# A change to a kernel

A Trainium2 kernel in Tile. Each change is traced through the code before it is run; then its result is given, and at the end why.

## The inputs

From the reference program:

~~~python
kernel_name = 'mk_xattn_seq_d4_seqx_r8_d997e7'
~~~

The reference program's inputs, by name, type and shape:

~~~text
x: float32 [32, 64, 256]
ctx_2048: float32 [32, 64, 256]
mask_BxS2_ik0: int32 [32, 64]
mask_1x1xSxS2_fc1: float32 [1, 1, 64, 64]
mask_Bx1xSxS2_ff1: float32 [32, 1, 64, 64]
mask_BxS2_bf1: bool [32, 64]
L0_xattn_q_w: float32 [256, 256]
L0_xattn_q_b: float32 [256]
L0_xattn_kv_w: float32 [256, 512]
L0_xattn_kv_b: float32 [512]
L0_xattn_out_w: float32 [256, 256]
L0_xattn_out_b: float32 [256]
L0_xattn_postnorm_w: float32 [256]
L0_xattn_mlp_w1: float32 [256, 1024]
L0_xattn_mlp_b1: float32 [1024]
L0_xattn_mlp_w2: float32 [1024, 256]
L0_xattn_mlp_b2: float32 [256]
L1_xattn_ln1_w: float32 [256]
L1_xattn_ln1_b: float32 [256]
L1_xattn_ln2_w: float32 [256]
L1_xattn_ln2_b: float32 [256]
L1_xattn_maa_x: float32 [256]
L1_xattn_maa_w: float32 [256]
L1_xattn_maa_k: float32 [256]
L1_xattn_maa_v: float32 [256]
L1_xattn_maa_r: float32 [256]
L1_xattn_maa_g: float32 [256]
L1_xattn_maa_w1: float32 [256, 160]
L1_xattn_maa_w2: float32 [5, 32, 256]
L1_xattn_time_decay: float32 [256]
L1_xattn_decay_w1: float32 [256, 64]
L1_xattn_decay_w2: float32 [64, 256]
L1_xattn_faaaa: float32 [32, 8, 1]
L1_xattn_Wr: float32 [256, 256]
L1_xattn_Wk: float32 [256, 256]
L1_xattn_Wv: float32 [256, 256]
L1_xattn_Wg: float32 [256, 256]
L1_xattn_Wo: float32 [256, 256]
L1_xattn_gn_w: float32 [256]
L1_xattn_gn_b: float32 [256]
L1_xattn_fmaa_k: float32 [256]
L1_xattn_fmaa_r: float32 [256]
L1_xattn_fWk: float32 [256, 256]
L1_xattn_fWr: float32 [256, 256]
L1_xattn_fWv: float32 [256, 256]
L2_xattn_ln1_s: float32 [256]
L2_xattn_ln1_b: float32 [256]
L2_xattn_w_qkv: float32 [256, 768]
L2_xattn_b_qkv: float32 [768]
L2_xattn_w_ao: float32 [256, 256]
L2_xattn_b_ao: float32 [256]
L2_xattn_ln2_s: float32 [256]
L2_xattn_ln2_b: float32 [256]
L2_xattn_w_q: float32 [256, 256]
L2_xattn_b_q: float32 [256]
L2_xattn_w_kv: float32 [256, 512]
L2_xattn_b_kv: float32 [512]
L2_xattn_w_co: float32 [256, 256]
L2_xattn_b_co: float32 [256]
L2_xattn_ln3_s: float32 [256]
L2_xattn_ln3_b: float32 [256]
L2_xattn_w1: float32 [256, 1024]
L2_xattn_b1: float32 [1024]
L2_xattn_w2: float32 [1024, 256]
L2_xattn_b2: float32 [256]
L3_xattn_Wq: float32 [256, 256]
L3_xattn_Wk: float32 [256, 256]
L3_xattn_Wv: float32 [256, 256]
L3_xattn_Wo: float32 [256, 256]
L3_xattn_ln_gamma: float32 [256]
L3_xattn_ln_beta: float32 [256]
L3_xattn_gate: float32 [1]
~~~

## The kernel

This version passes the check below. Parts that the changes do not touch are left out, as marked.

~~~python
from contextlib import ExitStack
import concourse.bass as bass
import concourse.tile as tile
from concourse import mybir
from concourse._compat import with_exitstack
from concourse.masks import make_identity
F32 = mybir.dt.float32
F32R = mybir.dt.float32r
BF16 = mybir.dt.bfloat16
AF = mybir.ActivationFunctionType
ALU = mybir.AluOpType
AX = mybir.AxisListType
PSUM = bass.MemoryType.PSUM
DRAM = bass.MemoryType.DRAM
P = 128
B, S, D = 32, 64, 256
NC = D // P
GB = 4
NG = B // GB
W_BUFS = 34
STAGES = 1
NL = 4
AHEAD = 0
AEV = 1
SLOTS = (13, 13, 13, 13)
STAGGER = 4
MIX = 2
OF3 = 2
PREF = 1
BANKS = (2, 2, 2, 2)
GT = GB * S
TT = GT // P
NH, DH = 16, 16
NP = NH // 2
DFF = 1024
NF = DFF // P
HS = 8
BIG = 1.0e30
T_ROW = [2 * (t % 4) + t // 4 for t in range(HS)]
VECS = [
# ... lines 41 to 47 left out
ROWS = ["l0_ob", "l0_b2", "l2_aob", "l2_cob", "l2_b2"]
VI = {n: i for i, n in enumerate(VECS)}
RI = {n: i for i, n in enumerate(ROWS)}
ENGINES = ("PE", "DVE", "Activation", "Pool", "SP")
LATENCY = {"PE": 40, "DVE": 34, "Activation": 33, "Pool": 34}
TO = {"PE": 20, "Pool": 48}
OVERLAP = {"DVE": 82, "Activation": 107, "Pool": 60}
TABLES = {"Exp": {0}, "Tanh": {0, 1}, "Gelu_apprx_tanh": {1}, "Sqrt": {2}}
ITEM = {"bfloat16": 2, "uint8": 1}
# ... lines 57 to 59 left out
        self.engine = str(ins.engine).split(".")[-1]
# ... lines 61 to 210 left out
    def buffers(n):
        t = 0.0
        need = defaultdict(list)
        for name in opens.get(n, ()):
            need[group[name]].append(turn[name])
        for key, turns in need.items():
            if min(turns) != begun[key] or len(free_at[key]) < len(turns):
                return None
            t = max(t, sorted(free_at[key])[len(turns) - 1])
        return t
# ... lines 221 to 252 left out
        op = ops[n]
        e = op.engine
        ready[e].discard(n)
        order.append(op.ins)
        for name in opens.get(n, ()):
            key = group[name]
            free_at[key].remove(min(free_at[key]))
            begun[key] += 1
        if op.queue == "DMA":
            free[e] = s + op.ns
            dma = max(dma, s + 1500) + op.bytes / 230
            end = max(s + 2150, dma)
        elif e == "PE":
            for c in op.cells:
                cell[c] = s + op.ns
            shape, issued, loaded, end = op.shape, s, s + op.load, s + op.ns + 165
        else:
            if op.table:
                table = op.table & table or op.table
            end = (max(s, lock) if op.lock else s) + op.ns
            if op.lock:
                lock = end
            free[e] = end
        for k in op.succs:
            waits[k] -= 1
            to = ops[k].engine
            if n in ops[k].behind:
                at[k] = max(at[k], s)
            elif not (e == to == "PE"):
                at[k] = max(at[k], end + (60 if op.queue == "DMA" else LATENCY[e] + TO.get(to, 0)))
            if not waits[k]:
                ready[to].add(k)
        for name in {a[0] for a in op.access}:
            if name in group:
                over[name] = max(over[name], end)
                left[name] -= 1
                if not left[name]:
                    free_at[group[name]].append(over[name] + 60)
    return order
def order_instructions(tc, groups):
    order = list_schedule(trace_graph(tc, groups))
    follows = mybir.DependencyInfo(mybir.DependencyClass.NoSync, mybir.DependencyReason.DATA)
    for a, b in zip(order, order[1:]):
        tc.add_manual_dep(b, a.name, follows, reason="order")
GROUPS = {}
class Lane:
    def __init__(self, ctx, tc, n):
        self.work = ctx.enter_context(tc.tile_pool(name=f"work{n}", bufs=1))
        self.small = ctx.enter_context(tc.tile_pool(name=f"small{n}", bufs=2))
        self.ps = ctx.enter_context(tc.tile_pool(name=f"ps{n}", bufs=1, space=PSUM))
        self.hbm = ctx.enter_context(tc.tile_pool(name=f"hbm{n}", bufs=1, space=DRAM))
        self.n = n
        self.uid = 0
    def _tile(self, pool, shape, tag, bufs, dt):
        self.uid += 1
        kw = {} if bufs is None else {"bufs": bufs}
        name = f"{tag}_{self.n}_{self.uid}"
        space = {id(self.ps): "PSUM", id(self.hbm): "DRAM"}.get(id(pool), "SBUF")
        GROUPS[name] = space, (id(pool), tag), bufs or (2 if pool is self.small else 1)
        return pool.tile(shape, dt, tag=tag, name=name, **kw)
    def s(self, dt=F32):
        return self._tile(self.work, [P, 2 * GB * (S + 1)], "s", SLOTS[self.n], dt)
    def d(self, dt=F32):
        return self.s(dt)[:, :512]
    def tmp(self, shape, tag, dt=F32, bufs=None):
        return self._tile(self.small, shape, tag, bufs, dt)
    def dram(self, shape):
        return self._tile(self.hbm, shape, "vd", None, F32)
    def bank(self, tag):
        return self._tile(self.ps, [P, 512], "bank", BANKS[self.n], F32)
@with_exitstack
def kernel_body(ctx: ExitStack, tc: tile.TileContext, a: dict, out: bass.AP):
    nc = tc.nc
    const = ctx.enter_context(tc.tile_pool(name="const", bufs=1))
    wpool = ctx.enter_context(tc.tile_pool(name="weights", bufs=1))
    lanes = [Lane(ctx, tc, n) for n in range(NL)]
    PAIRS = ""
    uid = [0]
    GROUPS.clear()
    hbm = ctx.enter_context(tc.tile_pool(name="hbm", bufs=1, space=DRAM))
    def mk(pool, shape, tag, bufs=None, dt=F32):
        uid[0] += 1
        kw = {} if bufs is None else {"bufs": bufs}
        name = f"{tag}_{uid[0]}"
        space = bass.MemoryType.DRAM if pool is hbm else bass.MemoryType.SB
        GROUPS[name] = space, (id(pool), tag), bufs or 1
        return pool.tile(shape, dt, tag=tag, name=name, **kw)
    def token_major(dram, g):
        rows = dram.rearrange("b s d -> (b s) d")
        return rows[g * GT : (g + 1) * GT, :].rearrange("(i p) d -> p i d", p=P)
    ident = mk(const, [P, P], "ident")
    make_identity(nc, ident)
    eps5 = mk(const, [P, 1], "eps5")
    nc.gpsimd.memset(eps5, 1e-5)
    neghalf = mk(const, [P, TT], "neghalf")
    nc.gpsimd.memset(neghalf, -0.5)
    c01 = mk(const, [P, NC, 2, B], "c01")
    s0T = mk(const, [P, NC, HS, B], "s0T")
    xd = [mk(hbm, [GT, D], f"xd{g}") for g in range(NG)]
    cxd = [mk(hbm, [2, P, NC, GT], f"cxd{g}") for g in range(NG)]
    def load_x(L, g):
        x = tok2(L.s())
        nc.sync.dma_start(out=x, in_=xd[g].rearrange("(i p) d -> p i d", p=P))
        return x
    def store_x(x, g):
        nc.sync.dma_start(out=xd[g].rearrange("(i p) d -> p i d", p=P), in_=x)
    def tok2(t):
        return t[:, :512].rearrange("p (i d) -> p i d", d=D)
    def feat2(t):
        return t[:, :512].rearrange("p (c t) -> p c t", c=NC)
    done = [0] * 4
    ended = [0] * 4
    idle = list(range(1, NL)) or [0]
    def stage():
        if sum(done) == 1:
            idle.append(idle.pop(0))
            return tok2(lanes[idle[-1]].d())
        return mk(wpool, [P, NC, D], "stage", STAGES)
    def load_plain(name, row0=0, col0=0, into=None):
        w = mk(wpool, [P, NC, D], "w", W_BUFS) if into is None else into
        nc.sync.dma_start(
            out=w,
            in_=a[name][row0 : row0 + D, col0 : col0 + D].rearrange("(c p) n -> p c n", p=P),
        )
        return w
    def load_w(name, row0=0, col0=0):
        w = load_plain(name, row0, col0, stage())
        hi, lo = (mk(wpool, [P, NC, D], "w", W_BUFS, F32R) for _ in range(2))
        nc.scalar.copy(hi, w)
        nc.vector.tensor_tensor(lo, w, hi.bitcast(F32), ALU.subtract)
        return hi, lo
    def split(L, src, eng=None):
        hi, lo = (feat2(L.s(F32R)) for _ in range(2))
        nc.scalar.copy(hi, src)
        (eng or nc.vector).tensor_tensor(lo, src, hi.bitcast(F32), ALU.subtract)
        return hi, lo
    def matmul(out, lhsT, rhs, start, stop):
        (lf, l), (rf, r) = lhsT, rhs
        if not isinstance(l, tuple):
            nc.tensor.matmul(out, lhsT=lf(l), rhs=rf(r), start=start, stop=stop)
            return
        for n, (u, v) in enumerate(((0, 0), (0, 1), (1, 0))):
            nc.tensor.matmul(
                out, lhsT=lf(l[u]), rhs=rf(r[v]), start=start and n == 0, stop=stop and n == 2
            )
    ones_j = mk(const, [P, 2, 2, DH], "ones_j")
    ones_bd = mk(const, [P, 2, DH], "ones_bd")
    nc.gpsimd.memset(ones_j, 0.0)
    nc.gpsimd.memset(ones_bd, 0.0)
    for j in range(2):
        nc.gpsimd.memset(ones_j[:, j, j, :], 1.0)
        nc.gpsimd.memset(ones_bd[j * S : (j + 1) * S, j, :], 1.0)
    ones_j = ones_j.rearrange("p i j d -> p i (j d)")
    ones_bd = ones_bd.rearrange("p j d -> p (j d)")
    vecs = mk(const, [P, len(VECS), NC], "vecs")
    nc.scalar.dma_start(out=vecs, in_=a["vecs"].rearrange("p (v c) -> p v c", c=NC))
    ind = mk(const, [P, 2], "ind")
    nc.scalar.dma_start(out=ind, in_=a["ind"])
    par = mk(const, [P, 2], "par")
    nc.scalar.dma_start(out=par, in_=a["par"])
    half_bf = mk(const, [2, P], "half_bf", dt=BF16)
    halfT = mk(const, [2, P], "halfT")
    nc.scalar.dma_start(out=halfT, in_=a["half"].rearrange("p j -> j p"))
    nc.vector.tensor_copy(half_bf, halfT)
    def vec(name, c):
        return vecs[:, VI[name], c : c + 1]
    def chunk8(name, oc):
        return vecs[:, VI[name] + oc // NC, oc % NC : oc % NC + 1]
    rows = {}
    rows_d = mk(hbm, [len(ROWS), D], "rows_d")
    def load_row(name, src=a["rows"]):
        rows[name] = mk(const, [P, D], "row", 3)
        nc.sync.dma_start(out=rows[name], in_=src[RI[name], :].partition_broadcast(P))
        return rows[name]
    def row(name, n):
        return rows[name].unsqueeze(1).to_broadcast([P, n, D])
    def transpose_tokens(L, src, evac):
        ps = feat2(L.bank("T"))
        for c in range(NC):
            for i in range(TT):
                nc.tensor.transpose(
                    ps[:, c, i * P : (i + 1) * P], src[:, i, c * P : (c + 1) * P], ident
                )
        evac(ps)
    def each(fn):
        def evac(ps):
            for c in range(NC):
                fn(c, ps[:, c, :])
        return evac
    def rsqrt(dst, src, scale, eps, n):
        nc.gpsimd.tensor_scalar(dst, src, scale, eps, ALU.mult, ALU.add)
        nc.gpsimd.tensor_tensor(dst, dst, neghalf[:, :n], ALU.pow)
    def layernorm_T(L, src, eps, w, b, pair=True):
        st = L.tmp([P, TT, 6], "bnst")
        mv = L.tmp([P, TT, 2], "bnmv")
        for i in range(TT):
            nc.vector.bn_stats(st[:, i, :], src[:, i, :])
            nc.vector.bn_aggr(mv[:, i, :], st[:, i, :])
        rstd = L.tmp([P, TT], "rstd")
        rsqrt(rstd, mv[:, :, 1], 1.0, eps, TT)
        xn = tok2(L.s())
        for i in range(TT):
            nc.vector.tensor_scalar(
                xn[:, i, :], src[:, i, :], mv[:, i, 0:1], rstd[:, i : i + 1],
                ALU.subtract, ALU.mult,
            )
        t = feat2(L.s())
        transpose_tokens(
            L, xn,
            each(lambda c, ps: nc.scalar.activation(
                t[:, c, :], ps, AF.Identity, bias=vec(b, c), scale=vec(w, c)
            )),
        )
        return split(L, t) if pair else t
    def project_T(L, w, src, evac):
        ps = feat2(L.bank("A"))
        for oc in range(NC):
            for kc in range(NC):
                matmul(
                    ps[:, oc, :],
                    (lambda m: m[:, kc, oc * P : (oc + 1) * P], w),
                    (lambda m: m[:, kc, :], src),
                    start=kc == 0,
                    stop=kc == NC - 1,
                )
        evac(ps)
    def project(L, srcs, ws, evac):
        ps = tok2(L.bank("A"))
        n = len(srcs) * NC
        for i in range(TT):
            for kc in range(n):
                matmul(
                    ps[:, i, :],
                    (lambda m: m[:, kc % NC, i, :], srcs[kc // NC]),
                    (lambda m: m[:, kc % NC, :], ws[kc // NC]),
                    start=kc == 0,
                    stop=kc == n - 1,
                )
        evac(ps)
    def by_tile(pair):
        if not isinstance(pair, tuple):
            return pair.rearrange("p c (i t) -> p c i t", i=TT)
        return tuple(m.rearrange("p c (i t) -> p c i t", i=TT) for m in pair)
    def msplit(L, src, k):
        return split(L, src) if k in PAIRS else src
    def mload(k, *args, **kw):
        return load_w(*args, **kw) if k in PAIRS else load_plain(*args, **kw)
    def queries(L, w, src, bias):
        q = [feat2(L.s()) for _ in range(2)]
        def evac(ps):
            for u in range(2):
                on = par[:, u : u + 1]
                if bias is None:
                    nc.scalar.activation(q[u], ps, AF.Copy, scale=on)
                else:
                    for c in range(NC):
                        nc.scalar.activation(
                            q[u][:, c, :], ps[:, c, :], AF.Identity, bias=bias[:, c, u : u + 1],
                            scale=on,
                        )
        project_T(L, w, src, evac)
        return lambda r, c, seq: q[r % 2][half_rows(r), c, seq * S : (seq + 1) * S]
    def half_rows(r):
        return slice(64 * (r // 2), 64 * (r // 2) + 64)
    def masked_bias(name, mask):
        t = mk(const, [P, NC, 2], "bias_" + name)
        for c in range(NC):
            nc.vector.tensor_scalar(t[:, c, :], mask, vec(name, c), None, ALU.mult)
        return t
    def bd_keys(dst, src, c, bias):
        for j in range(2):
            if bias is None:
                nc.scalar.activation(dst(j), src, AF.Copy, scale=ind[:, j : j + 1])
            else:
                nc.scalar.activation(
                    dst(j), src, AF.Identity, bias=bias[:, c, j : j + 1], scale=ind[:, j : j + 1]
                )
    def keys64(L, w, src, bias):
        k = [L.d().rearrange("p (b j s) -> p b j s", b=GB, j=2) for _ in range(NC)]
        project_T(
            L, w, src,
            each(lambda c, ps: bd_keys(
                lambda j: k[c][:, :, j, :], ps.rearrange("p (b s) -> p b s", s=S), c, bias
            )),
        )
        return lambda r, c, seq: k[c][half_rows(r), seq].rearrange("p j s -> p (j s)")
    def values64(L, w, src):
        v = [L.d().rearrange("p (i g e) -> p i g e", g=NP, e=32) for _ in range(2)]
        for b in range(2):
            nc.gpsimd.memset(v[b], 0.0)
        def evac(ps):
            for b in range(2):
                for j in range(2):
                    nc.scalar.copy(
                        v[b][64 * j : 64 * j + 64, :, :, 16 * j : 16 * j + 16],
                        ps[64 * b : 64 * b + 64].rearrange("p i (g j d) -> p i g j d", j=2, d=DH)[
                            :, :, :, j
                        ],
                    )
        project(L, [by_tile(src)], [w], evac)
        return v
    def softmax_unit(L, s, n, scale, in_place=False):
        sv = s.rearrange("p (m n) -> p m n", n=n)
        m = 512 // n
        mx = L.tmp([P, m], "mx")
        nc.vector.tensor_reduce(mx, sv, AX.X, ALU.max)
        d = s if in_place else L.d()
        nc.vector.tensor_tensor(
            d.rearrange("p (m n) -> p m n", n=n), sv,
            mx.unsqueeze(2).to_broadcast([P, m, n]), ALU.subtract,
        )
        pt = L.bank("T")
        for i in range(4):
            nc.tensor.transpose(pt[:, i * P : (i + 1) * P], d[:, i * P : (i + 1) * P], ident)
        e = L.d()
        nc.scalar.activation(e, pt, AF.Exp, scale=scale)
        return e
    def reciprocals(L, sums, n):
        b = n // 32
        t = L.d()[:, :n]
        nc.vector.transpose(t, sums)
        once = L.tmp([P, 16, 2], "once", bufs=1)[:, :b]
        nc.vector.reciprocal(once, t.rearrange("p (b j d) -> p b j d", j=2, d=DH)[:, :, :, 0])
        rec = L.d()[:, :n]
        nc.vector.transpose(
            rec.rearrange("p (b j d) -> p b j d", j=2, d=DH),
            once.unsqueeze(3).to_broadcast([P, b, 2, DH]),
        )
        return rec
    def split_outputs(L, out):
        pair = msplit(L, out, "o")
        if not isinstance(pair, tuple):
            return pair.rearrange("p i (c t) -> p c i t", c=NC)
        return tuple(m.rearrange("p i (c t) -> p c i t", c=NC) for m in pair)
    def attention64(L, q, k, v, scale, masked):
        def scores(r):
            sc = L.bank("A")
            begun = masked(sc, False)
            for i in range(2):
                for c in range(NC):
                    for b in range(2):
                        seq = 2 * i + b
                        o = (i * NC + c) * P
                        nc.tensor.matmul(
                            sc[64 * b : 64 * b + 64, o : o + P],
                            lhsT=q(r, c, seq), rhs=k(r, c, seq),
                            start=not begun,
                            stop=not begun or (i, c) == (1, NC - 1),
                        )
            return sc
        es = []
        sc = scores(0)
        for r in range(4):
            m, own = masked(sc, True), sc
            sc = scores(r + 1) if r < 3 else None
            es.append(softmax_unit(L, m, S, scale, m is not own))
            yield
        out = L.s()[:, :512].rearrange("p (i n) -> p i n", i=TT)
        sums = L.bank("A")
        for r in range(4):
            nc.tensor.matmul(
                sums[32 * r : 32 * r + 32, :], lhsT=ones_bd, rhs=es[r], start=True, stop=True
            )
        rec = reciprocals(L, sums, 512)
        pv = L.bank("A")
        for i in range(TT):
            for c in range(NC):
                for b in range(2):
                    n = i * D + (c * 2 + b) * S
                    for r in range(4):
                        nc.tensor.matmul(
                            pv[32 * r : 32 * r + 32, n : n + S],
                            lhsT=v[b][:, i, 4 * c + r, :], rhs=es[r][:, n : n + S],
                            start=True, stop=True,
                        )
        nc.vector.tensor_tensor(out.rearrange("p i n -> p (i n)"), pv, rec, ALU.mult)
        yield
        return split_outputs(L, out)
    def mlp(L, nT, w1, b1, w2, evac):
        hs = []
        for o, w in enumerate(w1):
            h = feat2(L.d())
            project_T(
                L, w, nT,
                each(lambda c, ps: nc.scalar.activation(
                    h[:, c, :], ps, AF.Gelu_apprx_tanh, bias=chunk8(b1, NC * o + c)
                )),
            )
            hs.append(by_tile(msplit(L, h, "h")))
            yield
        project(L, hs, w2, evac)
        yield
    def fold_value_bias(vb, w, name):
        w = load_plain(w, into=stage())
        ps = lanes[0].bank("A")[:, :D]
        for kc in range(NC):
            b = lanes[0].d()[:, :P]
            nc.vector.tensor_copy(b, vec(vb, kc).to_broadcast([P, P]))
            nc.tensor.matmul(ps, lhsT=b, rhs=w[:, kc, :], start=kc == 0, stop=kc == NC - 1)
        r = lanes[0].d()[0:1, :D]
        nc.sync.dma_start(out=r, in_=a["rows"][RI[name] : RI[name] + 1, :])
        nc.vector.tensor_tensor(r, ps[0:1], r, ALU.add)
        nc.sync.dma_start(out=rows_d[RI[name] : RI[name] + 1, :], in_=r)
    W = {}
    def weights0():
# ... lines 658 to 673 left out
    def key_mask(L, name, g, dt, width):
        m = L.tmp([2, TT, S], "m2", dt, 1)
        nc.sync.dma_start(
            out=m,
            in_=a[name][g * GB : (g + 1) * GB, :].rearrange("(i b) k -> b i k", b=2),
        )
        f = L.tmp([2, TT, width], "f2", BF16, 1)
        if width > S:
            nc.gpsimd.memset(f[:, :, S:], 0.0)
        nc.vector.tensor_scalar(f[:, :, :S], m, 0.0, -BIG, ALU.is_equal, ALU.mult)
        return f
    def context_T(L, g):
        cx = tuple(feat2(L.s(F32R)) for _ in range(2))
        for n, m in enumerate(cx):
            nc.sync.dma_start(out=m.bitcast(F32), in_=cxd[g][n])
        return cx
    def block0(L, g):
# ... lines 691 to 694 left out
        for i in range(TT):
# ... lines 696 to 698 left out
            for c in range(NC):
                for h, src in enumerate((ctx_t, x[:, i, :])):
                    nc.tensor.transpose(ps[:, c, h], src[:, c * P : (c + 1) * P], ident)
            lat = L.d()[:, :D].rearrange("p (c t) -> p c t", c=NC)
            nc.scalar.copy(lat, ps[:, :, 1])
# ... lines 704 to 712 left out
            )
            nc.gpsimd.tensor_tensor(
                c01[:, :, :, seqs].rearrange("p c u b -> p c b u"), ch, cl, ALU.add
            )
# ... lines 717 to 725 left out
            for u in range(2):
                for c in range(NC):
                    nc.scalar.activation(
                        q[:, u, c, :], ps[:, c, :], AF.Identity, bias=W["qb0"][:, c, u : u + 1],
                        scale=par[:, u : u + 1],
                    )
            kk = [
# ... lines 733 to 752 left out
            for b in range(2):
                nc.gpsimd.memset(v[b][:, :, 1:3, :], 0.0)
                for h in range(2):
                    nc.scalar.copy(
# ... lines 757 to 806 left out
            if ct is None:
                ct = L.d().rearrange("p (i n) -> p i n", i=TT)
            nc.vector.tensor_tensor(ct[:, i], pv, rec, ALU.mult)
            yield
        cT = split_outputs(L, ct)
        at = tok2(L.s())
        nc.gpsimd.tensor_tensor(at, x, row("l0_ob", TT), ALU.add)
        project(
            L, [cT], [W["l0_ow"]],
            lambda ps: nc.vector.tensor_tensor(at, ps, at, ALU.add),
        )
        yield
        ss = L.tmp([P, TT], "ss")
        xn = tok2(L.s())
        for i in range(TT):
            nc.scalar.activation(
                xn[:, i, :], at[:, i, :], AF.Square, accum_out=ss[:, i : i + 1]
            )
        rstd = L.tmp([P, TT], "rstd")
        rsqrt(rstd, ss, 1.0 / D, 1e-6, TT)
        for i in range(TT):
            nc.vector.tensor_scalar(
                xn[:, i, :], at[:, i, :], rstd[:, i : i + 1], None, ALU.mult
            )
        nT = feat2(L.s())
        transpose_tokens(
            L, xn,
            each(lambda c, ps: nc.scalar.activation(
                nT[:, c, :], ps, AF.Copy, scale=vec("l0_pn", c)
            )),
        )
        nT = split(L, nT)
        nc.gpsimd.tensor_tensor(x, x, row("l0_b2", TT), ALU.add)
        yield
        yield from mlp(L, nT, W["l0_w1"], "l0_b1a", W["l0_w2"], residual(x))
        store_x(x, g)
    def residual(x):
        return lambda ps: nc.vector.tensor_tensor(x, ps, x, ALU.add)
    def weights1():
# ... lines 846 to 849 left out
        for n in range(0, 5, 2):
# ... lines 851 to 858 left out
            lo = W["maa2"][64:, n : n + m]
            nc.vector.tensor_tensor(lo, w[64:], lo.bitcast(F32), ALU.subtract)
        yield
        W["dec1"] = mk(const, [P, NC, 64], "dec1")
# ... lines 863 to 873 left out
        for c in range(NC):
            nc.gpsimd.tensor_scalar(
                W["same"][:, c], W["same"][:, c], vec("faaaa", c), None, ALU.mult
            )
        W["center"] = mk(const, [P, P], "center")
# ... lines 879 to 899 left out
        nc.vector.tensor_scalar(
            W["gn2"], vecs[:, VI["gn_w"] : VI["gn_w"] + 2, :], 0.5, None, ALU.mult
        )
        for n in ("Wo", "fWk", "fWr", "fWv"):
# ... lines 904 to 908 left out
    def shifted(L, xT, token, g):
        sx = feat2(L.s())
        sv = sx.rearrange("p c (b s) -> p c b s", s=S)
        xv = xT.rearrange("p c (b s) -> p c b s", s=S)
        for c in range(NC):
            nc.vector.tensor_tensor(
                sv[:, c, :, 1:], xv[:, c, :, : S - 1], xv[:, c, :, 1:], ALU.subtract
            )
        nc.vector.tensor_tensor(
            sv[:, :, :, 0], c01[:, :, token, g * GB : (g + 1) * GB], xv[:, :, :, 0], ALU.subtract
        )
        return sx
    def mixed(L, xT, sx, name):
        t = feat2(L.s())
        for c in range(NC):
            nc.vector.scalar_tensor_tensor(
                t[:, c, :], sx[:, c, :], vec(name, c), xT[:, c, :], ALU.mult, ALU.add
            )
        return t
    def block1(L, g):
# ... lines 929 to 944 left out
        nc.scalar.copy(hi, t)
        nc.vector.tensor_tensor(lo, t, hi.bitcast(F32), ALU.subtract)
        stacks = []
        for q in range(3):
# ... lines 949 to 957 left out
        def token_mix(f, name, pair=True):
# ... lines 959 to 965 left out
            for c in range(NC):
                nc.vector.scalar_tensor_tensor(
                    xf[:, c, :], ps[:, c], vec(name, c), sx[:, c, :], ALU.add, ALU.mult
                )
            nc.gpsimd.tensor_tensor(xf, xf, xa, ALU.add)
            return msplit(L, xf, "x") if pair else xf
        vT, kT, rT, gT = (feat2(L.s()) for _ in range(4))
        vd = L.dram([NC, HS, P // HS, GT])
        def values(ps):
            nc.scalar.copy(vT, ps)
            nc.sync.dma_start(out=vd.rearrange("c t h n -> (t h) c n"), in_=vT)
        def silu2(ps):
            e = feat2(L.d())
            nc.scalar.activation(e, ps, AF.Tanh, scale=0.5)
            nc.vector.scalar_tensor_tensor(gT, e, 1.0, ps, ALU.add, ALU.mult)
        def decays(xw):
            ps = L.bank("A")[:64, :GT]
# ... lines 983 to 988 left out
            wT = L.s().rearrange("p (c b s) -> p c b s", c=NC, b=GB)
            nc.gpsimd.memset(wT[:, :, :, 0], 0.0)
            ps = feat2(L.bank("A"))
            ew = feat2(L.d())
# ... lines 993 to 997 left out
            for c in range(NC):
                nc.scalar.activation(ew[:, c], ps[:, c], AF.Exp, bias=vec("td", c))
            nc.scalar.activation(
                wT[:, :, :, 1:], ew.rearrange("p c (b s) -> p c b s", s=S), AF.Exp, scale=-1.0
            )
            return wT
# ... lines 1004 to 1019 left out
        ps = feat2(L.bank("A"))
        nc.vector.tensor_tensor(rk, rT, kT, ALU.mult)
        for c in range(NC):
            nc.tensor.matmul(ps[:, c], lhsT=W["same"][:, c], rhs=rk[:, c], start=True, stop=True)
        own = feat2(L.d())
        nc.vector.tensor_tensor(own, ps, vT, ALU.mult)
        yb = L.bank("T")
        y = feat2(yb)
        yield
        def per_t(m):
            return m.rearrange("p (b s) -> p b s", s=S).unsqueeze(1).to_broadcast([P, 2, GB, S])
        for c in range(NC):
            sts = []
            for t in range(0, HS, 2):
# ... lines 1034 to 1040 left out
                st = L.s().rearrange("p (u b s) -> p u b s", u=2, b=GB)
                nc.gpsimd.tensor_copy(
                    st[:, :, :, 0], s0T[:, c, t : t + 2, g * GB : (g + 1) * GB]
                )
                nc.vector.tensor_tensor(st[:, :, :, 1:], vs, per_t(kT[:, c, :]), ALU.mult)
                for u in range(2):
                    f = st[:, u].rearrange("p b s -> p (b s)")
                    nc.vector.tensor_tensor_scan(
                        f, wT[:, c].rearrange("p b s -> p (b s)"), f, 0.0, ALU.mult, ALU.add
                    )
                st = st[:, :, :, :S]
                nc.vector.tensor_tensor(st, st, per_t(rT[:, c, :]), ALU.mult)
                sts.extend((t + u, st[:, u]) for u in range(2))
                if len(sts) == 4:
# ... lines 1055 to 1072 left out
        def by_t(m):
            return m.rearrange("p (n t h) -> p n t h", t=HS, h=P // HS)
        def by_h(m):
            return m.rearrange("p (n h) -> p n h", h=P // HS)
        sq = L.d()
        nc.scalar.activation(sq, yc, AF.Square)
        var = L.tmp([P, n], "gvar", bufs=1)
        nc.vector.tensor_reduce(
            by_h(var), by_t(sq).rearrange("p n t h -> p n h t"), AX.X, ALU.add
        )
        nc.scalar.activation(var, var, AF.Sqrt, scale=1.0 / HS, bias=eps5)
        nc.vector.reciprocal(var, var)
        yn = tok2(L.s())
        nc.vector.tensor_tensor(
            by_t(yn.rearrange("p i d -> p (i d)")), by_t(yc),
            by_h(var).unsqueeze(2).to_broadcast([P, TT * NC, HS, P // HS]), ALU.mult,
        )
        yg = feat2(L.s())
        def gated(ps):
            for c in range(NC):
                nc.scalar.activation(
                    yg[:, c, :], ps[:, c], AF.Identity,
                    bias=W["gn2"][:, 1, c : c + 1], scale=W["gn2"][:, 0, c : c + 1],
                )
            nc.gpsimd.tensor_tensor(yg, yg, gT, ALU.mult)
        transpose_tokens(L, yn, gated)
        x = load_x(L, g)
# ... lines 1100 to 1107 left out
        def relu2(ps):
            nc.scalar.activation(kk, ps, AF.Relu)
            nc.gpsimd.tensor_tensor(kk, kk, kk, ALU.mult)
        project_T(L, W["fWk"], xk, relu2)
        rr = tok2(L.s())
        def receptance(ps):
            nc.scalar.activation(rr, ps, AF.Tanh, scale=0.5)
            nc.gpsimd.tensor_scalar(rr, rr, 0.5, 0.5, ALU.mult, ALU.add)
        project(L, [by_tile(xr)], [W["fWr"]], receptance)
        yield
        def channel_out(ps):
            nc.vector.tensor_tensor(rr, ps, rr, ALU.mult)
            nc.gpsimd.tensor_tensor(x, x, rr, ALU.add)
        project(L, [by_tile(msplit(L, kk, "k"))], [W["fWv"]], channel_out)
        store_x(x, g)
# ... lines 1123 to 1153 left out
    def mask_fill(f, m):
        nc.gpsimd.tensor_scalar(f, m, -1.0, 40000.0, ALU.add, ALU.mult)
    def block2(L, g):
        x = load_x(L, g)
        m2 = L.tmp([P, TT, S], "m2", bufs=1)
        nc.sync.dma_start(
            out=m2,
            in_=a["mask2"][g * GB : (g + 1) * GB, 0].rearrange("(i b) q k -> (b q) i k", b=2),
        )
        f2 = L.tmp([P, TT, S], "f2", bufs=1)
        mask_fill(f2, m2)
        def masked(m, f):
            def fn(sc, done):
                if not done:
                    return False
                s = L.d()
                sv, scv = (t.rearrange("p (i n k) -> p i n k", i=2, k=S) for t in (s, sc))
                nc.vector.tensor_tensor(sv, scv, m, ALU.mult)
                nc.gpsimd.tensor_tensor(sv, sv, f, ALU.add)
                return s
            return fn
        def self_wide(m):
            return m.unsqueeze(1).unsqueeze(1).to_broadcast([P, 2, 4, S])
        def cross_wide(m):
            return m.unsqueeze(2).to_broadcast([P, 2, 4, S])
# ... lines 1179 to 1183 left out
        v = values64(L, W["l2_v"], hT)
        nc.gpsimd.tensor_tensor(x, x, row("l2_aob", TT), ALU.add)
        yield
        cT = yield from attention64(
# ... lines 1188 to 1196 left out
        q = queries(L, W["l2_cq"], hT, W["cqb2"])
        nc.gpsimd.tensor_tensor(x, x, row("l2_cob", TT), ALU.add)
        yield
        cT = yield from attention64(L, q, k, v, 0.25, masked(cross_wide(m2), cross_wide(f2)))
        project(L, [cT], [W["l2_co"]], residual(x))
        yield
        hT = layernorm_T(L, x, 1e-5, "l2_ln3_s", "l2_ln3_b")
        nc.gpsimd.tensor_tensor(x, x, row("l2_b2", TT), ALU.add)
        yield
        yield from mlp(L, hT, W["l2_w1"], "l2_b1a", W["l2_w2"], residual(x))
        store_x(x, g)
    def weights3():
        yield 0
        W["l3_wq"] = mload("q", "l3_wq")
        W["gate"] = mk(const, [P, 1], "gate")
        nc.sync.dma_start(out=W["gate"], in_=a["gate"].partition_broadcast(P))
        nc.scalar.activation(W["gate"], W["gate"], AF.Tanh)
        for n in ("l3_wk", "l3_wv"):
            W[n] = load_w(n)
        yield
        W["l3_wo"] = mload("o", "l3_wo")
    def block3(L, g):
# ... lines 1219 to 1222 left out
        def masked(sc, done):
            if not done:
                nc.tensor.matmul(
                    sc.rearrange("p (i n k) -> p i n k", i=2, k=S), lhsT=half_bf,
                    rhs=mb.unsqueeze(2).to_broadcast([2, 2, 4, S]),
                    start=True, stop=False,
                )
            return sc if done else True
# ... lines 1231 to 1245 left out
        def store(ps):
            nc.vector.scalar_tensor_tensor(x, ps, W["gate"], x, ALU.mult, ALU.add)
            nc.sync.dma_start(out=token_major(out, g), in_=x)
        project(L, [cT], [W["l3_wo"]], store)
# ... lines 1250 to 1252 left out
    def next_job(running):
        mixing = sum(r is not None and r[0] == 1 for r in running)
        ready = [
            b for b in range(4)
            if done[b] < NG and (b == 0 or ended[b - 1] > done[b])
            and (b < 2 or done[{2: 0, 3: OF3}[b]] == NG)
        ]
        if not ready:
            return None
        b = 1 if 1 in ready and mixing < MIX else min(ready, key=lambda b: (b == 1, PREF * b))
        done[b] += 1
        return b, done[b] - 1
    glob = [tc.cur_priority]
    def advance(it):
        want = glob[0]
        cur = tc.cur_priority
        with tc.high_priority(offset=cur - want):
            r = next(it, StopIteration)
            glob[0] += tc.cur_priority - want
        return r
# ... lines 1273 to 1275 left out
    def load_part(b, n):
        if wanted[b] is StopIteration or parts[b] >= n:
            return True
        if wanted[b] is not None and ended[wanted[b]] < NG:
            return False
        wanted[b] = advance(loaders[b])
        parts[b] += 1
        return parts[b] >= n or wanted[b] is StopIteration
# ... lines 1284 to 1288 left out
        for n, L in enumerate(lanes):
# ... lines 1290 to 1308 left out
    def l0(n):
        return np.asarray(i["L0_xattn_" + n])
    def l1(n):
        return np.asarray(i["L1_xattn_" + n])
    def l2(n):
        return np.asarray(i["L2_xattn_" + n])
    def l3(n):
        return np.asarray(i["L3_xattn_" + n])
# ... lines 1317 to 1381 left out
def _build(arrays):
# ... lines 1383 to 1386 left out
    args = {
        n: nc.dram_tensor(f"in_{n}_dram", v.shape, _mybir.dt.from_np(v.dtype), kind="ExternalInput").ap()
        for n, v in arrays.items()
    }
    out = nc.dram_tensor("out_0_dram", (B, S, D), F32, kind="ExternalOutput").ap()
# ... lines 1392 to 1394 left out
def kernel(**inputs):
    from concourse.bass_utils import run_bass_kernel_spmd as _run
    arrays = _arrays(inputs)
    nc = _build(arrays)
    r = _run(nc, [{f"in_{n}_dram": v for n, v in arrays.items()}], core_ids=[0])
    return r.results[0]["out_0_dram"]
~~~

## The check

Each version is built for the chip and then run in the instruction-level simulator with its race detector on. The run must end, and the outputs must be finite and agree with the reference within bounds. A version can fail by a data race, a semaphore race, a deadlock, NaN or inf, wrong values, a read of memory that it has not written, or a refusal by the build. The simulator fills memory that was never written with NaN and refuses most reads of bytes that still belong to an earlier tile. Tile gives a tile its slot at its first write; tiles of one tag take their slots in the order in which the code first writes them, while other ready work may be reordered; a deadlock over slots is found when the kernel is built.

## Change 1, to the kernel above

~~~diff
--- before.py
+++ after.py
@@ -450,11 +450,13 @@
             nc.vector.bn_aggr(mv[:, i, :], st[:, i, :])
         rstd = L.tmp([P, TT], "rstd")
         rsqrt(rstd, mv[:, :, 1], 1.0, eps, TT)
+        shift = L.tmp([P, TT], "shift")
+        nc.vector.scalar_tensor_tensor(shift, mv[:, :, 0], -1.0, rstd, ALU.mult, ALU.mult)
         xn = tok2(L.s())
         for i in range(TT):
-            nc.vector.tensor_scalar(
-                xn[:, i, :], src[:, i, :], mv[:, i, 0:1], rstd[:, i : i + 1],
-                ALU.subtract, ALU.mult,
+            nc.scalar.activation(
+                xn[:, i, :], src[:, i, :], AF.Identity, bias=shift[:, i : i + 1],
+                scale=rstd[:, i : i + 1],
             )
         t = feat2(L.s())
         transpose_tokens(
~~~

### Trace

1. The single hunk lies in `layernorm_T`.
   - Added: `shift = L.tmp([P, TT], "shift")`, a new tag in each lane's `small` pool (default bufs 2, fp32, shape [128, 2]).
   - Added: a VectorE `scalar_tensor_tensor` that reads `mv[:, :, 0]` and `rstd` and writes `shift`.
   - Replaced: two VectorE `tensor_scalar` calls become two `nc.scalar.activation` calls, `AF.Identity`, `bias=shift[:, i : i + 1]`, `scale=rstd[:, i : i + 1]`, writing `xn[:, i, :]`. No PSUM bank, manual semaphore or DRAM tensor changes.

2. Constants: TT = GT // P = 256 // 128 = 2. `mv` is [128, 2, 2], so `mv[:, :, 0]` is [128, 2] with step 2 elements; `rstd` and `shift` are [128, 2] with step 1. Shapes agree.

3. Is the algebra the same? The old form is (src - mean) * rstd. `scalar_tensor_tensor(out, in0, scalar, in1, op0, op1)`, in the order that `mixed` uses, gives shift = (mean * -1.0) * rstd. ScalarE gives rstd * src + shift = rstd * (src - mean). With mean 0.5 and rstd 2, src 1.5: old 2.0; new shift -1.0, then 3.0 - 1.0 = 2.0. Sign and index match for i = 0 and i = 1.

4. Does rounding matter? The Trainium skill's ScalarE page gives func(scale * in + bias) with the affine as one fused multiply-add with a single rounding, and Identity has a budget of 1 ULP. The extra error is the rounding of mean * rstd, about 6e-8 times |mean| / std. It grows only if the mean dwarfs the deviation. The sources are rows of 256 features, and nothing printed gives them a large common offset. The input distribution itself is not printed, so a small doubt stays.

5. Who writes every byte before its read? `bn_aggr` writes `mv[:, 0, :]` and `mv[:, 1, :]`; `rsqrt` writes all of `rstd` on GpSimd, first with `tensor_scalar`, then with the `pow`. The new VectorE instruction follows both in the trace and writes both columns of `shift`. The activations then read columns 0 and 1. Tile tracks GpSimd to VectorE, VectorE to ScalarE and GpSimd to ScalarE as data dependencies and places the waits, the strided `mv` read included.

6. Are the operands legal? `bias` and `scale` are [128, 1] fp32 SBUF pointers, the form which the evacuation below in the same function uses through `vec(b, c)` and `vec(w, c)`. `xn` is an fp32 [128, 256] slice in SBUF. The VectorE instruction has two SBUF inputs, both starting at partition 0, hence one quadrant; the hang over differing start quadrants has no condition to meet. No accumulator, cast or PSUM operand enters.

7. Can slots deadlock? Call k opens `shift` number k. Its last reader is the i = 1 activation of the same call, and the function has no yield. Call 2 (the third) waits for number 0, whose readers depend on nothing later. The other tags keep their order of first writes: `rstd` then `xn` in "s", then bank "T", then `t`. `rstd` gains no reader beyond the point where `xn` is complete; `mv` is released sooner. The lane's 13 "s" slots carry the same lifetimes in program order.

8. Could the manual order edges form a cycle? `_tile` registers the new name in `GROUPS` with bufs 2, matching the pool. `list_schedule` opens a group's tiles only when `min(turns) == begun[key]`, that is in order. The earliest unissued instruction of the traced order always has its predecessors done and, by step 7, a slot to gain. `trace_graph` and `cost` are partly left out; the same two instruction kinds already pass through them elsewhere. Identity is absent from `TABLES`, yet the passing evacuations use it.

9. Activation tables: the Trainium skill says cheap functions such as copy and identity are filler in every set. Identity here needs no set that Exp, Tanh, Gelu or Sqrt lack.

10. Space: 2 floats are 8 bytes, padded to 32 per partition; times 2 bufs and 4 lanes this is 256 bytes. "s" takes 52 * 2080 = 108160 bytes, "w" 34 * 2048 = 69632, stage 2048: 179840 of roughly 212992. The constants in `weights1` and other parts are left out, so no total forms; the growth is small against the 33152 bytes left for them.

11. Weighing: no fault was found. The riskiest new access is ScalarE reading `shift`, closed by the full-width `scalar_tensor_tensor` write and Tile's tracked dependency. Residual doubts are the unseen SBUF total and rounding under a large mean. The forecast is a pass.

Verdict before the run: it passes the check (chance of passing: 90 in 100).

### Result

The version passed the check.

## Why change 1 passed

A near version was refused by the build:

~~~text
ValueError: I-1813: Engine Pool is invalid for TensorScalarPtr instruction. Must be DVE. A scalar_tensor_tensor runs only on the Vector engine (DVE), and the compiler refuses the program. Use nc.vector.scalar_tensor_tensor
  line 1305, in kernel_body: if advance(it) is StopIteration:
  line 1272, in advance: r = next(it, StopIteration)
  line 932, in block1: xa = layernorm_T(L, x, 1e-5, "ln1_w", "ln1_b", pair=False)
  line 454, in layernorm_T: nc.gpsimd.scalar_tensor_tensor(shift, mv[:, :, 0], -1.0, rstd, ALU.mult, ALU.mult)
~~~

From that version to this one:

~~~diff
--- before.py
+++ after.py
@@ -452,5 +452,5 @@
         rsqrt(rstd, mv[:, :, 1], 1.0, eps, TT)
         shift = L.tmp([P, TT], "shift")
-        nc.gpsimd.scalar_tensor_tensor(shift, mv[:, :, 0], -1.0, rstd, ALU.mult, ALU.mult)
+        nc.vector.scalar_tensor_tensor(shift, mv[:, :, 0], -1.0, rstd, ALU.mult, ALU.mult)
         xn = tok2(L.s())
         for i in range(TT):
~~~

The change moves the normalisation in `layernorm_T` from VectorE to ScalarE. It could most easily have broken at the new helper instruction, on two counts.

The first is its engine. The line is `nc.vector.scalar_tensor_tensor(shift, mv[:, :, 0], -1.0, rstd, ALU.mult, ALU.mult)`. The near version differs only in writing `nc.gpsimd.scalar_tensor_tensor`, and its build stopped with "Engine Pool is invalid for TensorScalarPtr instruction. Must be DVE", reached from `block1` through `layernorm_T`. The deciding rule comes from that message: `scalar_tensor_tensor` runs only on the Vector engine. The two `rsqrt` instructions just before are `tensor_scalar` and `tensor_tensor` on `nc.gpsimd`, which build, so the neighbours give no warning.

The second is the value. `shift` holds -mean * rstd for both columns, and the activation forms rstd * src + shift, which equals (src - mean) * rstd. The write covers [128, 2] before either `shift[:, i : i + 1]` is read, and Tile orders the Pool, Vector and Scalar accesses by their data dependencies.

The trace in hindsight. The forecast was right. Step 3 (same algebra), step 5 (every byte of `shift` written first) and step 6 (operands) decided it. Step 6 checked memory, partitions and dtype but did not state that `scalar_tensor_tensor` must be on VectorE, the point that the near version's message shows; step 1 had only recorded the engine. Steps 4, 8 and 10 left doubts over the input distribution, `trace_graph` and `cost`, and the SBUF total, all resting on left-out code. The result settles them for this check: values within bounds, no cycle in the order, and enough space. Behaviour on a chip was not run.

To carry over. When a change adds a `scalar_tensor_tensor`, check that it is issued on `nc.vector`, even if its input was just made on `nc.gpsimd`. When a subtract-then-multiply becomes a scale-and-bias activation, check that the bias is -mean * rstd and is written for every column read.
